# A change to a kernel

A Trainium2 kernel in raw Bass. Each change is traced through the code before it is run; then its result is given, and at the end why.

## The inputs

From the reference program:

~~~python
kernel_name = 'mk_gnn_resnorm_d1_gnn_r8_b59937'
_drawn_inputs = setup_inputs
def setup_inputs(seed: int=0):
    np.random.seed(seed)
    _w = jnp.asarray
    def _rec_inputs():
        import jax
        import jax.numpy as jnp
        _gk = jax.random.key(seed)
        x = 3.989e-05 + 0.1 * jax.random.normal(jax.random.fold_in(_gk, 1), (12500, 64), jnp.float32)
        _s = jax.random.randint(jax.random.fold_in(_gk, 2), (100000,), 0, 12500, jnp.int32)
        _d = jax.random.randint(jax.random.fold_in(_gk, 3), (100000,), 0, 12500, jnp.int32)
        _loop = jnp.arange(12500, dtype=jnp.int32)
        src = jnp.concatenate([_s, _d, _loop])
        dst = jnp.concatenate([_d, _s, _loop])
        _o = jnp.argsort(dst, stable=True)
        src = src[_o]
        dst = dst[_o]
        edge_type_64 = jax.random.randint(jax.random.fold_in(_gk, 12), (212500,), 0, 64, jnp.int32)
        return (x, src, dst, edge_type_64)
    x, src, dst, edge_type_64 = _rec_inputs()
    def _L0_gnn_setup():
        import jax, jax.numpy as jnp
        import numpy as np
        N_HOPS = 2
        NEG_SLOPE = 0.2
        def _hop(emb, head, tail, rel_e, W, N):
            a_input = jnp.concatenate([emb[head], emb[tail]], axis=-1)
            e = jnp.sum(a_input @ W * rel_e, axis=-1)
            e = jax.nn.leaky_relu(e, NEG_SLOPE)
            seg_max = jax.ops.segment_max(e, head, num_segments=N)
            ex = jnp.exp(e - seg_max[head])
            denom = jax.ops.segment_sum(ex, head, num_segments=N)
            alpha = ex / denom[head]
            agg = jax.ops.segment_sum(emb[tail] * alpha[:, None], head, num_segments=N)
            return agg + emb
        key = jax.random.key(seed)
        k1, k2, k3, k4, k5 = jax.random.split(key, 5)
        N, E, D, R = (12500, 200000, 64, 64)
        edge_index = jax.random.randint(k1, (2, E), 0, N, dtype=jnp.int64)
        edge_type = jax.random.randint(k2, (E,), 0, R, dtype=jnp.int64)
        entity_emb = jax.random.normal(k3, (N, D), dtype=jnp.float32) * 0.1
        relation_emb = jax.random.normal(k4, (R, D), dtype=jnp.float32) * 0.1
        W = jax.random.normal(k5, (2 * D, D), dtype=jnp.float32) * 0.1
        return {'edge_index': edge_index, 'edge_type': edge_type, 'entity_emb': entity_emb, 'relation_emb': relation_emb, 'W': W}
    _L0_gnn_all = _L0_gnn_setup()
    _L0_gnn_in = {k: v for k, v in _L0_gnn_all.items() if k in ('relation_emb', 'W')}
    del _L0_gnn_all
    return {'x': x, 'src': src, 'dst': dst, 'edge_type_64': edge_type_64, 'L0_gnn_relation_emb': _L0_gnn_in['relation_emb'], 'L0_gnn_W': _L0_gnn_in['W']}
def setup_inputs(seed=0):
    import zlib
    import numpy as np
    out = dict(_drawn_inputs(seed))
    spreads = {}
    factors = {'L0_gnn_relation_emb': 4.163, 'L0_gnn_W': 4.238}
    for name, (base, spread) in spreads.items():
        noise = np.random.default_rng([zlib.crc32(name.encode()), seed]).standard_normal(out[name].shape)
        drawn = base * np.exp(spread * noise) if base else spread * noise
        out[name] = jnp.asarray(drawn.astype(out[name].dtype))
    for name, factor in factors.items():
        out[name] = (out[name] * factor).astype(out[name].dtype)
    return out
~~~

## The kernel

This version passes the check below. Parts that the changes do not touch are left out, as marked.

~~~python
import concourse.bass as bass
from concourse import mybir
from contextlib import ExitStack
def gnn_kernel(nc, x, src, dst, etype, rel, W, out):
    f32, i32, bf16 = mybir.dt.float32, mybir.dt.int32, mybir.dt.bfloat16
    ALU, ACT, AX = mybir.AluOpType, mybir.ActivationFunctionType, mybir.AxisListType
    L = 128
    N, D = x.shape
    E = src.shape[0]
    T = rel.shape[0]
    HOPS = 2
    NB = -(-(N + 1) // L)
    NP = NB * L
    COLS = -(-E // (L * 64)) * 64
# ... lines 15 to 19 left out
    V = D + 1
    S = V + 1
    RW = D + T + 3
# ... lines 23 to 28 left out
    ctx = ExitStack()
    with ctx:
        def sem(name):
            return ctx.enter_context(nc.semaphore(name))
        def sb(scope, name, shape, dt=f32):
            return scope.enter_context(nc.sbuf_tensor(name, shape, dt))
        def pb(scope, name, shape, dt=f32):
            return scope.enter_context(nc.psum_tensor(name, shape, dt))
        def reached(step, k):
            return not isinstance(step, int) or step >= k
        class Chain:
            def __init__(self, eng, s, start=0, turn=None):
                self.eng, self.sem, self.n, self.base, self.turn = eng, s, start, 0, turn
            def __call__(self, ins):
                ins.then_inc(self.sem, 1)
                self.n += 1
                self.eng.wait_ge(self.sem, self.base + self.n)
                if self.turn is not None:
                    self.eng.sem_inc(self.turn, 1)
        def rounds(eng, chain, n, links, body, peel=1):
            for i in range(peel):
                body(i)
            before = chain.n
            with eng.Fori(peel, n) as i:
                chain.base = (i - peel) * links
                body(i)
                assert chain.n == before + links, chain.n - before
            chain.n, chain.base = before + (n - peel) * links, 0
# ... lines 57 to 63 stand in the diff
        pbase = sb(ctx, "pbase", [L, 1])
        base = sb(ctx, "base", [L, NB])
        cnt = sb(ctx, "cnt", [L, NB])
        startix = sb(ctx, "startix", [L, NB], i32)
        endix = sb(ctx, "endix", [L, NB], i32)
        has = sb(ctx, "has", [L, NB])
        emb = sb(ctx, "emb", [L, NB, D])
        wqp = sb(ctx, "wqp", [D, 2 * T])
        psc_sem, pcar, hf_ok, six_ok = sem("p_scattered"), sem("p_carried"), sem("hf_ok"), sem("six_ok")
        pcarry = sb(ctx, "pcarry", [L, T])
# ... lines 74 to 80 stand in the diff
        hfirst = sb(ctx, "hfirst", [L, 1], i32)
# ... lines 82 to 88 stand in the diff
                table[:, r, :, :, :], iota2[:, 0:width, :].unsqueeze(1).to_broadcast([L, 2, width, 2]),
                digits[:, bass.ds(4 * q, 4)].rearrange("p (a c) -> p a c", c=2).unsqueeze(2).to_broadcast([L, 2, width, 2]),
                ALU.is_equal)
        tables = ExitStack()
        ps = sb(tables, "ps0", [L, NB, T])
        early = ExitStack()
        recc = sb(early, "recc", [L, 3, COLS])
# ... lines 96 to 100 left out
        before = sb(early, "before", [1, RW])
# ... lines 102 to 108 left out
        ZR = COLS // 16
        x_zero = sem("x_zero")
        tqw, node_T, node_e, node_m, node_q = (sem(n) for n in ("tqw", "node_T", "node_e", "node_m", "node_q"))
        hloads, loads, const, wqp_ok = (sem(n) for n in ("hloads", "loads", "const", "wqp_ok"))
        with ExitStack() as s0:
            raw = sb(s0, "raw", [L, 3, KB, L], i32)
            rawf = sb(s0, "rawf", [L, 3, KB, L])
# ... lines 116 to 122 stand in the diff
            pads, rawf_ok, tr_ok, ev_ok, w_tr, w_ev, win_tr, win_ev, lim_ok, lim_tr = (sem(n) for n in (
                "pads", "rawf_ok", "tr_ok", "ev_ok", "w_tr", "w_ev", "win_tr", "win_ev", "lim_ok", "lim_tr"))
            GT = KB // 4 + 1
            full = (KB - 1) * L * L
            rows, rest = divmod(E - full, L)
            NPARTS = 2 + (rest > 0)
            n_loads = 2 * NPARTS + 6
            WC = COLS // 4
            block = s0.enter_context(nc.Block())
            @block.sync
            def _(sp):
# ... lines 134 to 144 left out
                sp.dma_start(w1[0:T, 2, :], rel).then_inc(loads, 16)
# ... lines 146 to 150 left out
            def _(gp):
# ... lines 152 to 156 left out
                nc.gpsimd.memset(onesf[:, :], 1.0).then_inc(pads, 1)
                gp.wait_ge(pads, 6)
                nc.gpsimd.affine_select(out=ident[:, :], in_=onesf[:, :], pattern=[[-1, L]], compare_op=ALU.is_equal,
                                        fill=0.0, base=0, channel_multiplier=1).then_inc(const, 1)
                nc.gpsimd.affine_select(out=trif[:, :], in_=onesf[:, :], pattern=[[1, L]], compare_op=ALU.is_gt,
# ... lines 162 to 168 stand in the diff
                nc.gpsimd.iota(pcol[:, :], pattern=[[0, 1]], base=0, channel_multiplier=1,
                               allow_small_or_imprecise_dtypes=True).then_inc(const, 1)
            @block.tensor
            def _(pe):
                pe.wait_ge(const, 6)
                for n, k in enumerate((2, 0, 1)):
                    pe.wait_ge(rawf_ok, n + 1)
                    for g in range(GT):
# ... lines 177 to 179 left out
                        for t in range(4 * g, min(4 * g + 4, KB)):
                            last = nc.tensor.transpose(psA[m % 4][:, (t % 4) * L:(t % 4 + 1) * L], rawf[:, k, t, :], ident[:, :])
                        last.then_inc(tr_ok, 1)
                pe.wait_ge(loads, 16 * n_loads)
                for k in range(3):
                    last = nc.tensor.transpose(psw[0:D, k * D:(k + 1) * D], w1[:, k, :], ident[0:D, 0:D])
                last.then_inc(w_tr, 1)
                pe.wait_ge(w_ev, 1)
                nc.tensor.matmul(psw[0:D, 0:T], wT[:, 0, :], wT[:, 2, :], start=True, stop=True)
                nc.tensor.matmul(psw[0:D, T:2 * T], wT[:, 1, :], wT[:, 2, :], start=True, stop=True).then_inc(w_tr, 1)
# ... lines 190 to 196 left out
            def _(act):
# ... lines 198 to 205 left out
                nc.scalar.copy(wqp[:, :], psw[0:D, 0:2 * T]).then_inc(wqp_ok, 1)
            @block.vector
            def _(dve):
# ... lines 209 to 223 left out
                for k in range(4):
                    dve.wait_ge(win_tr, k + 1)
                    last = nc.vector.tensor_scalar(t0b[:, k * WC // 4:(k + 1) * WC // 4], psA[k][:, 0:WC // 4], float(NP - L), None, ALU.min)
# ... lines 227 to 234 left out
                nc.vector.tensor_tensor(lim[:, 4:5], lim[:, 2:3], lim[:, 3:4], ALU.mult).then_inc(lim_ok, 1)
# ... lines 236 to 242 left out
        with ExitStack() as s1:
# ... lines 244 to 252 left out
            z_ok, oh_ok, h_used, cnt_ok, pre_ok, stg_ok = (sem(n) for n in ("z_ok", "oh_ok", "h_used", "cnt_ok", "pre_ok", "stg_ok"))
# ... lines 254 to 256 left out
            def _(sp):
                sp.wait_ge(z_ok, 1)
                with sp.Fori(0, ZR) as i:
                    sp.dma_start(xz[:, bass.ds(i * 16 * T, 16 * T)], zeros[:, :]).then_inc(x_zero, 16)
# ... lines 261 to 263 left out
                sp.dma_start(tq[:, D:D + T].rearrange("(b p) d -> p b d", p=L), qs[:, :, :]).then_inc(tqw, 16)
                sp.wait_ge(tqw, 48)
            @block.tensor
            def _(pe):
                def body(i, nodes=False):
                    for u in range(8):
                        q = 8 * i + u
                        pe.wait_ge(oh_ok, q + 1)
                        for c in range(4):
                            last = nc.tensor.matmul(psc[:, 0:NB], pairl[:, u % 4, c // 2, :, c % 2], pairb[:, u % 4, c // 2, :, c % 2],
                                                    start=isinstance(i, int) and i == 0 and u == 0 and c == 0,
                                                    stop=isinstance(i, int) and i == HR - 1 and u == 7 and c == 3)
                        last.then_inc(h_used, 1)
                        if nodes and u == 2:
                            pe.wait_ge(stg_ok, i)
                            pe.sem_inc(pe_turns, 1)
                            nc.tensor.transpose(psE[:, 0, :], stage[:, 0, :], ident[:, :])
                            nc.tensor.transpose(psE[:, 1, :], stage[:, 1, :], ident[:, :]).then_inc(node_T, 1)
                        if nodes and u == 5:
                            pe.wait_ge(node_e, i)
                            nc.tensor.matmul(psQ[:, 0, :], eT[:, 0, :], wqp[:, :], start=True, stop=True)
                            nc.tensor.matmul(psQ[:, 1, :], eT[:, 1, :], wqp[:, :], start=True, stop=True).then_inc(node_m, 1)
# ... lines 286 to 294 left out
            def _(act):
                with act.Fori(1, NB // 2 + 1) as i:
                    b = 2 * i - 2
                    nc.scalar.copy(stage[:, :, :], emb[:, bass.ds(b, 2), :]).then_inc(stg_ok, 1)
# ... lines 299 to 302 left out
                    nc.scalar.copy(ps[:, bass.ds(b, 2), :], psQ[:, 0:2, T:2 * T]).then_inc(node_q, 1)
            @block.vector
            def _(dve):
                link = Chain(dve, dve_links, chain_at["dve"])
                nc.vector.memset(zeros[:, :], 0.0).then_inc(z_ok, 1)
                def body(i):
                    for u in range(8):
                        q = 8 * i + u
                        if reached(q, 4):
                            dve.wait_ge(h_used, q - 3)
                        one_hot(pairl, hl, L, q, u % 4)
                        one_hot(pairb, hb, NB, q, u % 4).then_inc(oh_ok, 1)
# ... lines 315 to 324 left out
        with ExitStack() as s3:
# ... lines 326 to 336 left out
            rankix = sb(s3, "rankix", [L, 4, 8], i32)
            tix = sb(s3, "tix", [L, 2, 16], i32)
            recst = sb(s3, "recst", [L, 4, 8, RW])
            psT = [pb(s3, f"psT{k}", [L, 2, 4, L], bf16) for k in range(2)]
            psU = pb(s3, "psU", [L, 2, 4, L], bf16)
            psS = pb(s3, "psS", [L, 4, L])
# ... lines 343 to 350 stand in the diff
            RR = Q4 // 8
            block = s3.enter_context(nc.Block())
            @block.sync
            def _(sp):
                def windows(i):
                    for u in range(8):
                        q = 8 * i + u
                        if reached(q, 4):
                            sp.wait_ge(rmm_ok, q - 3)
                            sp.sem_inc(sp_turns, 1)
                        t0 = sp.value_load(t0i[0:1, bass.ds(q, 1)], min_val=0, max_val=NP - L)
                        sp.dma_start(win[:, u % 4, 0, :], tq[bass.ds(t0, L), :]).then_inc(win_ok[u % 4], 16)
# ... lines 363 to 368 left out
                with sp.Else():
                    sp.sem_inc(sp_turns, 1)
            @block.gpsimd
            def _(gp):
                def rows_in(q, u):
                    if reached(q, 4):
                        gp.wait_ge(rmm_ok, q - 3)
                        gp.sem_inc(turns, 1)
# ... lines 377 to 381 left out
                def scatter(g, n):
                    gp.wait_ge(row_out, 2 * n + 2)
                    gp.sem_inc(turns, 1)
                    gp.wait_ge(grp_ok, n + 1)
                    gp.sem_inc(turns, 1)
# ... lines 387 to 390 left out
                def both(i):
                    for h in range(2):
                        gp.wait_ge(tix_ok, 2 * i + h + 1)
                        gp.sem_inc(turns, 1)
# ... lines 395 to 418 left out
            def _(dve):
                link = Chain(dve, dve_links, chain_at["dve"])
                def counts(q, u):
                    dve.wait_ge(h_ok, q + 1)
                    if reached(q, 1):
                        dve.wait_ge(r_ok, q)
                    nc.vector.tensor_tensor(ring_r[:, u % 4, :, :], psH[:, :, 0:NB],
                                            ring_r[:, (u - 1) % 4, 3:4, :].to_broadcast([L, 4, NB]), ALU.add).then_inc(r_ok, 1)
                def priors(q, u):
                    dve.wait_ge(same_ok, q + 1)
                    nc.vector.scalar_tensor_tensor(prior[:, u % 2, :, :], psS[:, :, :], 2.0,
                                                   trib[:, :].unsqueeze(1).to_broadcast([L, 4, L]),
                                                   ALU.is_equal, ALU.mult).then_inc(s_ok, 1)
                def ranks(q, u, i):
                    g, k = (u // 2) % 4, u % 2
                    if k == 0:
                        if reached(q, 8):
                            dve.wait_ge(scat[g], OUT * (i + u // 8))
                            dve.sem_inc(dve_turns, 1)
                        nc.vector.tensor_copy(recst[:, g, :, TAIL:RW], recc[:, :, bass.ds(4 * q, 8)].rearrange("p k c -> p c k"))
                    dve.wait_ge(g_ok, q + 1)
# ... lines 440 to 442 left out
                    nc.vector.tensor_reduce(rank[:, :], masked[:, :, :], AX.X, ALU.add).then_inc(m_ok, 1)
                    dve.wait_ge(m_ok, q + 1)
                    last = nc.vector.tensor_copy(rankix[:, g, 4 * k:4 * k + 4], rank[:, :])
                    if k == 1:
                        last.then_inc(grp_ok, 1)
                def body(i):
                    for u in range(8):
                        q = 8 * i + u
                        if u % 4 == 0:
                            if reached(q, 8):
                                dve.wait_ge(rmm_ok, q - 4)
                                dve.sem_inc(dve_turns, 1)
                            nc.vector.tensor_copy(tix[:, u // 4, :], recc[:, 0, bass.ds(4 * q, 16)]).then_inc(tix_ok, 1)
                        one_hot(pairl, hl, L, q, u % 4)
                        one_hot(pairb, hb, NB, q, u % 4)
                        one_hot(pairt, ub, L, q, u % 4).then_inc(oh2, 1)
                        if reached(q, 1):
                            counts(q - 1, u - 1)
                        if reached(q, 2):
                            priors(q - 2, u - 2)
                        if reached(q, 3):
                            ranks(q - 3, u - 3, i)
# ... lines 465 to 473 left out
            def _(pe):
                def pair(table, u, c):
                    return table[:, u % 4, c // 2, :, c % 2]
                def flip(q, u):
# ... lines 478 to 480 left out
                    for c in range(4):
                        nc.tensor.transpose(psT[u % 2][:, 0, c, :], pair(pairl, u, c), identb[:, :])
                        nc.tensor.transpose(psT[u % 2][0:NB, 1, c, :], pair(pairb, u, c), identb[:, :])
                        last = nc.tensor.transpose(psU[:, 0, c, :], pair(pairt, u, c), identb[:, :])
                    last.then_inc(t_ok, 1)
                def hist(q, u):
                    if reached(q, 1):
                        pe.wait_ge(r_ok, q)
                    for c in range(4):
                        for b in range(c + 1):
                            last = nc.tensor.matmul(psH[:, c, 0:NB], pair(pairl, u, b), pair(pairb, u, b), start=b == 0, stop=b == c)
                    last.then_inc(h_ok, 1)
                def same(q, u):
# ... lines 494 to 496 left out
                    for c in range(4):
                        nc.tensor.matmul(psS[:, c, :], oTb[:, u % 4, c, :], oTb[:, u % 4, c, :], start=True, stop=False)
                        last = nc.tensor.matmul(psS[:, c, :], oTc[:, u % 4, c, :], oTc[:, u % 4, c, :], start=False, stop=True)
                    last.then_inc(same_ok, 1)
                def rows_of(q, u, n, fit):
                    pe.wait_ge(win_ok[u % 4], (16 if fit else 64) * n)
                    if reached(q, 2):
                        pe.wait_ge(row_out, q - 1)
                    for c in range(4):
                        last = nc.tensor.matmul(psR[u % 2][:, c, :], oTt[:, u % 4, c, :], win[:, u % 4, 0 if fit else c, :], start=True, stop=True)
                    last.then_inc(rmm_ok, 1)
                def candidates(q, u):
                    pe.wait_ge(s_ok, q + 1)
                    pe.wait_ge(r_ok, q + 1)
                    if reached(q, 1):
                        pe.wait_ge(m_ok, q)
                    for c in range(4):
                        r = ring_r[:, u % 4, c - 1, :] if c else ring_r[:, (u - 1) % 4, 3, :]
                        nc.tensor.matmul(psG[:, c, 0:NB], oTf[:, u % 4, c, :], r, start=True, stop=False)
                        last = nc.tensor.matmul(psG[:, c, 0:NB], prior[:, u % 2, c, :], pair(pairb, u, c), start=False, stop=True)
                    last.then_inc(g_ok, 1)
                def program(fit):
                    def body(i):
                        for u in range(8):
                            q = 8 * i + u
                            flip(q, u)
                            hist(q, u)
                            if reached(q, 1):
                                same(q - 1, u - 1)
                                rows_of(q - 1, u - 1, 2 * i + (u - 1) // 4 + 1, fit)
                            if reached(q, 2):
                                candidates(q - 2, u - 2)
# ... lines 529 to 542 left out
            def _(act):
                def rows_out(q, u, i):
                    g, k = (u // 2) % 4, u % 2
                    act.wait_ge(rmm_ok, q + 1)
                    if k == 0 and reached(q, 8):
                        act.wait_ge(scat[g], OUT * (i + u // 8))
                    nc.scalar.copy(recst[:, g, 4 * k:4 * k + 4, 0:D + T], psR[u % 2][:, :, :]).then_inc(row_out, 1)
                def body(i):
                    for u in range(8):
                        q = 8 * i + u
                        act.wait_ge(t_ok, q + 1)
                        if reached(q, 4):
                            act.wait_ge(g_ok, q - 3)
                            act.wait_ge(rmm_ok, q - 3)
                        nc.scalar.copy(oTb[:, u % 4, :, :], psT[u % 2][:, 0, :, :])
                        nc.scalar.copy(oTc[:, u % 4, :, :], psT[u % 2][0:NB, 1, :, :])
                        nc.scalar.copy(oTf[:, u % 4, :, :], psT[u % 2][:, 0, :, :])
                        nc.scalar.copy(oTt[:, u % 4, :, :], psU[:, 0, :, :]).then_inc(oT_ok, 1)
                        if reached(q, 2):
                            rows_out(q - 2, u - 2, i)
# ... lines 563 to 569 left out
        seg_sum, cut_ok, cutT_ok = sem("seg_sum"), sem("cut_ok"), sem("cutT_ok")
        with ExitStack() as s4:
            hff = sb(s4, "hff", [L, 3])
            rl = sem("rl")
# ... lines 574 to 591 left out
            def _(dve):
# ... lines 593 to 603 left out
                link(nc.vector.tensor_copy(res[:, :, :], emb[:, :, :]))
                chain_at["dve"] = link.n
        tables.close()
        J = 16
        B = COLS // J
# ... lines 609 to 614 stand in the diff
        xl = [sem(f"xl{k}") for k in range(2)]
        so = [sem(f"so{k}") for k in range(2)]
        tl_ok, tlT_ok, aw2_ok, ex2_ok, cv_ok, cvT_ok, fx, d_ok, e2_ok, fix_ok, sq_ok, sqr_ok, row_ok, sr_ok, out_ok, y_ok = (sem(n) for n in (
            "tl_ok", "tlT_ok", "aw2_ok", "ex2_ok", "cv_ok", "cvT_ok", "fx", "d_ok", "e2_ok", "fix_ok", "sq_ok", "sqr_ok", "row_ok", "sr_ok", "out_ok", "y_ok"))
        e_new, T_new, eT_new, m_new, p_new = (sem(n) for n in ("e_new", "T_new", "eT_new", "m_new", "p_new"))
        lots0 = NB // 7
        rows_ok = [sem(f"rows_ok{g}") for g in range(NB // 7)]
        NG = 7
        NS = NB // NG
        for hop in range(HOPS):
            with ExitStack() as s6:
                ix = sb(s6, f"ix{hop}", [L, 4, J], i32)
                sorted_rows = hop == 0
                G = sb(s6, f"G{hop}", [L, 4, J, RW if sorted_rows else D + T])
                Xb = sb(s6, f"Xb{hop}", [L, 2, J, T])
# ... lines 630 to 637 stand in the diff
                dd = sb(s6, f"dd{hop}", [L, J])
                aw = sb(s6, f"aw{hop}", [L, 2, 2, J])
                ew = sb(s6, f"ew{hop}", [L, 2, 2, J])
                WR = sb(s6, f"WR{hop}", [L, V, J + 1])
                AE = sb(s6, f"AE{hop}", [L, 2, V, J + 1])
                ST = sb(s6, f"ST{hop}", [L, 2, V, J + 1])
                OR = sb(s6, f"OR{hop}", [L, 2, J, S])
# ... lines 645 to 653 left out
                hb0 = hop * B
                hr0 = hop * BR
                xv = x_head.rearrange("(p j) t -> p j t", p=L)
                sv = states.rearrange("(p j) t -> p j t", p=L)
                @block.sync
                def _(sp):
# ... lines 660 to 686 stand in the diff
                    with sp.Fori(1, BR - 1) as i:
                        body(i)
                    body(BR - 1, True)
                    store(B - 2, 2, 0)
                    store(B - 1, 3, 0)
                    for k in range(2):
                        sp.wait_ge(so[k], 16 * (B // 2) * (hop + 1))
# ... lines 694 to 701 stand in the diff
                            gp.sem_inc(turns, 1)
                        p = u % 2
                        nc.gpsimd.tensor_tensor(dif[:, p, 1:J], G[:, u, 1:J, HEAD], G[:, u, 0:J - 1, HEAD], ALU.subtract)
                        link(nc.gpsimd.tensor_tensor(dif[:, p, 0:1], G[:, u, 0:1, HEAD], G[:, (u - 1) % 4, J - 1:J, HEAD], ALU.subtract))
                        link(nc.gpsimd.tensor_tensor(dif[:, p, :], dif[:, p, :], dif[:, p, :], ALU.mult))
                        link(nc.gpsimd.tensor_scalar(dif[:, p, :], dif[:, p, :], -1.0, 1.0, ALU.mult, ALU.add))
                        link(nc.gpsimd.tensor_scalar(kn[:, p, 0, :], dif[:, p, :], 0.0, None, ALU.max))
                        link(nc.gpsimd.tensor_scalar(kn[:, p, 1, :], kn[:, p, 0, :], -NEG, NEG, ALU.mult, ALU.add))
                        at = bass.ds(b * J, J)
                        nc.gpsimd.tensor_copy(keep[:, at], kn[:, p, 0, :])
# ... lines 712 to 723 stand in the diff
                            gp.wait_ge(ix_ok, b + 1)
                            gp.sem_inc(turns, 1)
                            for j in range(J):
                                nc.gpsimd.indirect_dma_start(
                                    G[:, u, j, :], None, tq, bass.IndirectOffsetOnAxis(ap=ix[:, u, j:j + 1], axis=0),
                                    bounds_check=NP - 1, oob_is_err=False).then_inc(gath[u], 16)
                    if sorted_rows:
# ... lines 731 to 737 stand in the diff
                        pe.wait_ge(cut_ok, 1)
                        nc.tensor.transpose(psx[0:S, 0:L], cut[:, :], ident[:, :]).then_inc(cutT_ok, 1)
                @block.scalar
# ... lines 741 to 746 stand in the diff
                        nc.scalar.copy(KE[:, u % 2, :, 1:J + 1],
                                       keep[:, bass.ds(b * J, J)].unsqueeze(1).to_broadcast([L, T, J])).then_inc(pin_ok, 1)
                    def weigh(b, u):
                        act.wait_ge(a_ok, hb0 + b + 1)
                        nc.scalar.activation(ew[:, u % 2, :, :], aw[:, u % 2, :, :], ACT.Exp).then_inc(m_set, 1)
                        act.wait_ge(m_set, hb0 + b + 1)
                        nc.scalar.copy(AE[:, u % 2, :, 1:J + 1],
                                       ew[:, u % 2, 0:1, :].to_broadcast([L, V, J])).then_inc(ae_ok, 1)
                    def pack(b, u, i):
                        act.wait_ge(st_ok, hb0 + b + 1)
                        if reached(b, 2):
# ... lines 758 to 775 stand in the diff
                @block.vector
                def _(dve):
                    link = Chain(dve, dve_links, chain_at["dve"])
                    def stage_ix(b, u):
# ... lines 780 to 802 stand in the diff
                                                          Mx[:, u, 0:1], ALU.add, ALU.max))
                        link(nc.vector.tensor_tensor(dd[:, :], Mx[:, u, 0:J], neg[:, bass.ds(b * J, J)], ALU.add))
                        nc.vector.tensor_tensor(aw[:, p, 0, :], dd[:, :], Mx[:, u, 1:J + 1], ALU.subtract)
                        nc.vector.tensor_tensor(aw[:, p, 1, :], el[:, :], Mx[:, u, 1:J + 1], ALU.subtract).then_inc(a_ok, 1)
# ... lines 807 to 814 stand in the diff
                        flat = lambda a: a[:, p, :, :].rearrange("p t j -> p (t j)")
                        nc.vector.tensor_tensor_scan(flat(ST), flat(AE), WR[:, :, :].rearrange("p t j -> p (t j)"),
                                                     0.0, ALU.mult, ALU.add).then_inc(st_ok, 1)
                        dve.wait_ge(st_ok, hb0 + b + 1)
                    def body(i, last=False):
                        for u in range(4):
# ... lines 821 to 826 stand in the diff
                    stage_ix(0, 0)
                    stage_ix(1, 1)
                    nc.vector.memset(Mx[:, 3, :], NEG)
                    nc.vector.memset(ST[:, 1, :, :], 0.0)
                    for k in range(2):
# ... lines 832 to 840 stand in the diff
                        assert link.n == before + LINKS, link.n - before
                    link.n, link.base = before + (BR - 2) * LINKS, 0
                    body(BR - 1, True)
                    sums(B - 1, 3)
# ... lines 845 to 847 left out
                    if sorted_rows:
# ... lines 849 to 855 left out
                        nc.vector.tensor_copy(cut[:, :], m1[:, 3:4].to_broadcast([L, S])).then_inc(cut_ok, 1)
# ... lines 857 to 859 left out
            with ExitStack() as s7:
# ... lines 861 to 886 left out
                def _(pe):
# ... lines 888 to 893 left out
                    if not final:
                        for g in range(NS):
# ... lines 896 to 898 left out
                            for k in range(NG):
                                last = nc.tensor.transpose(psE[0:D, k, :], emb[:, g * NG + k, :], ident[:, :])
                            last.then_inc(T_new, 1)
# ... lines 902 to 904 left out
                            for k in range(NG):
                                last = nc.tensor.matmul(psQ[g % 2][:, k, :], eTn[:, g % 2, k, :], wqp[:, :], start=True, stop=True)
                            last.then_inc(m_new, 1)
                @block.scalar
                def _(act):
# ... lines 910 to 919 left out
                    def tables_out(g):
# ... lines 921 to 926 left out
                        nc.scalar.copy(pn[:, part(g), :], psQ[g % 2][:, 0:NG, T:2 * T]).then_inc(p_new, 1)
# ... lines 928 to 973 left out
                def _(dve):
# ... lines 975 to 1001 left out
                    def flat(a, g):
                        return a[:, part(g), :].rearrange("p b d -> p (b d)")
# ... lines 1004 to 1013 left out
                    def unit(g, lot):
                        dve.wait_ge(sr_ok, lot + 1)
                        link(nc.vector.reciprocal(st[:, 0, part(g)], st[:, 2, part(g)]))
                        last = nc.vector.tensor_tensor(emb[:, part(g), :], emb[:, part(g), :], over(0, g), ALU.mult)
# ... lines 1018 to 1088 left out
~~~

## The check

Each version is built for the chip and then run in the instruction-level simulator with its race detector on. The run must end, and the outputs must be finite and agree with the reference within bounds. A version can fail by a data race, a semaphore race, a deadlock, NaN or inf, wrong values, a read of memory that it has not written, or a refusal by the build. The simulator fills memory that was never written with NaN and refuses most reads of bytes that still belong to an earlier tile. The race detector takes semaphore waits and drains, with what follows from them, as order. Queue order serves between TensorE's matmuls and transposes, except in the row-tile case below; on another engine it does not order a compute instruction's write after an earlier compute instruction's read, whatever the distance. It also counts as data races, when nothing orders them, two engines on one PSUM bank and 32-partition quadrant, reads included; two matmuls from different row tiles of one tiling mode into one bank and quadrant; and two Pool instructions in which different Q7 cores both read or both write the same 16 partitions, the cores being counted from each operand's start partition. A wait on an engine's compute instruction covers its earlier compute instructions. Most reads of SBUF or PSUM bytes last written under another tensor's name are refused, padding included.

## Change 1, to the kernel above

~~~diff
--- before.py
+++ after.py
@@ -57,7 +57,7 @@
         ident = sb(ctx, "ident", [L, L])
         identb = sb(ctx, "identb", [L, L], bf16)
         pcol = sb(ctx, "pcol", [L, 1])
-        iotaf = sb(ctx, "iotaf", [L, T])
+        iotap = sb(ctx, "iotap", [L, T, 2], bf16)
         trif = sb(ctx, "trif", [L, L])
         trib = sb(ctx, "trib", [L, L], bf16)
         onesf = sb(ctx, "onesf", [L, L])
@@ -74,7 +74,7 @@
         tail_state = sb(ctx, "tail_state", [L, S])
         tmp3 = sb(ctx, "tmp3", [L, NB])
         tails = sb(ctx, "tails", [L, COLS], i32)
-        types = sb(ctx, "types", [L, COLS])
+        types = sb(ctx, "types", [L, COLS], bf16)
         keep = sb(ctx, "keep", [L, COLS])
         neg = sb(ctx, "neg", [L, COLS])
         fixix = sb(ctx, "fixix", [L, 1], i32)
@@ -82,7 +82,7 @@
         cutT = sb(ctx, "cutT", [S, L])
         res = sb(ctx, "res", [L, NB, D])
         dve_links, act_links, pe_links, pool_links = (sem(n) for n in ("dve_links", "act_links", "pe_links", "pool_links"))
-        turns, pe_turns = sem("pool_turns"), sem("pe_turns")
+        turns, pe_turns, sp_turns = sem("pool_turns"), sem("pe_turns"), sem("sp_turns")
         chain_at = {"dve": 0, "act": 0, "pool": 0}
         def one_hot(table, digits, width, q, r):
             return nc.vector.tensor_tensor(
@@ -116,7 +116,7 @@
             w1 = sb(s0, "w1", [D, 3, D])
             wT = sb(s0, "wT", [D, 3, D])
             lim = sb(s0, "lim", [L, 8])
-            headi, digit = tails, types[:, :].bitcast(i32)
+            headi, digit = tails, res[:, :, :].rearrange("p b d -> p (b d)")[:, 0:COLS].bitcast(i32)
             t0b, uf = keep[:, 0:Q4], neg
             psA = [pb(s0, f"psA{k}", [L, 4 * L]) for k in range(4)]
             psw = pb(s0, "psw", [L, 4 * L])
@@ -162,7 +162,7 @@
                                         fill=0.0, base=0, channel_multiplier=-1).then_inc(const, 1)
                 nc.gpsimd.iota(iota2[:, :, :], pattern=[[1, L], [0, 2]], base=0, channel_multiplier=0,
                                allow_small_or_imprecise_dtypes=True).then_inc(const, 1)
-                nc.gpsimd.iota(iotaf[:, :], pattern=[[1, T]], base=0, channel_multiplier=0,
+                nc.gpsimd.iota(iotap[:, :, :], pattern=[[1, T], [0, 2]], base=0, channel_multiplier=0,
                                allow_small_or_imprecise_dtypes=True).then_inc(const, 1)
                 nc.gpsimd.iota(pbase[:, :], pattern=[[0, 1]], base=0, channel_multiplier=COLS,
                                allow_small_or_imprecise_dtypes=True).then_inc(const, 1)
@@ -343,8 +343,8 @@
             psG = pb(s3, "psG", [L, 4, L])
             psH = pb(s3, "psH", [L, 4, L])
             psR = [pb(s3, f"psR{k}", [L, 4, D + T]) for k in range(2)]
-            oh2, t_ok, h_ok, same_ok, g_ok, oT_ok, r_ok, s_ok, m_ok, grp_ok, tix_ok, rmm_ok, row_out, sp_turns, dve_turns = (sem(n) for n in (
-                "oh2", "t_ok", "h_ok", "same_ok", "g_ok", "oT_ok", "r_ok", "s_ok", "m_ok", "grp_ok", "tix_ok", "rmm_ok", "row_out", "sp_turns", "dve_turns"))
+            oh2, t_ok, h_ok, same_ok, g_ok, oT_ok, r_ok, s_ok, m_ok, grp_ok, tix_ok, rmm_ok, row_out, dve_turns = (sem(n) for n in (
+                "oh2", "t_ok", "h_ok", "same_ok", "g_ok", "oT_ok", "r_ok", "s_ok", "m_ok", "grp_ok", "tix_ok", "rmm_ok", "row_out", "dve_turns"))
             win_ok = [sem(f"win_ok{k}") for k in range(4)]
             scat = [sem(f"scat{k}") for k in range(4)]
             OUT = 8 * 16
@@ -609,6 +609,7 @@
         BR = B // 4
         ix_ok, pin_ok, a_ok, ae_ok, gfree, st_ok, or_ok, m_set, z_set = (sem(n) for n in (
             "ix_ok", "pin_ok", "a_ok", "ae_ok", "gfree", "st_ok", "or_ok", "m_set", "z_set"))
+        pex_ok, u_ok = sem("pex_ok"), sem("u_ok")
         gath = [sem(f"gath{k}") for k in range(4)]
         recl = [sem(f"recl{k}") for k in range(4)]
         seg_ok, prevh = sem("seg_ok"), sem("prevh")
@@ -630,8 +631,8 @@
                 Pin = sb(s6, f"Pin{hop}", [L, 2, T, J + 1])
                 KE = sb(s6, f"KE{hop}", [L, 2, T, J + 1])
                 Pex = sb(s6, f"Pex{hop}", [L, 2, T, J + 1])
-                U = sb(s6, f"U{hop}", [L, J, T])
-                OHt = sb(s6, f"OHt{hop}", [L, J, T])
+                U = sb(s6, f"U{hop}", [L, 2, J, T])
+                OHt = sb(s6, f"OHt{hop}", [L, J // 2, T, 2], bf16)
                 er = sb(s6, f"er{hop}", [L, J])
                 el = sb(s6, f"el{hop}", [L, J])
                 Mx = sb(s6, f"Mx{hop}", [L, 4, J + 1])
@@ -660,27 +661,30 @@
                     def load(b, u, i):
                         if reached(b, 2):
                             sp.wait_ge(pin_ok, hb0 + b - 1)
+                            sp.sem_inc(sp_turns, 1)
                         sp.dma_start(Xb[:, u % 2, :, :], xv[:, bass.ds(b * J, J), :]).then_inc(xl[u % 2], 16)
                     def store(b, u, i):
                         sp.wait_ge(or_ok, hb0 + b + 1)
+                        sp.sem_inc(sp_turns, 1)
                         sp.dma_start(sv[:, bass.ds(b * J, J), :], OR[:, u % 2, :, :]).then_inc(so[u % 2], 16)
                     def records(b, u):
                         if reached(b, 4):
                             sp.wait_ge(gfree, hb0 + b - 3)
-                            sp.wait_ge(seg_ok, b - 2)
+                            sp.sem_inc(sp_turns, 1)
                         sp.dma_start(G[:, u % 4, :, :], rv[:, bass.ds(b * J, J), :]).then_inc(recl[u % 4], 16)
-                    load(0, 0, 0)
                     if sorted_rows:
                         sp.dma_start(G[:, 3, J - 1, TAIL:RW], rec[0:EP, :].rearrange("(p j) k -> p j k", p=L)[:, 0, TAIL:RW]).then_inc(prevh, 16)
-                        records(0, 0)
-                        records(1, 1)
+                        for b in range(3):
+                            records(b, b)
+                    for b in range(3):
+                        load(b, b, 0)
                     def body(i, last=False):
                         for u in range(4):
                             b = 4 * i + u
-                            if not (last and u == 3):
-                                load(b + 1, u + 1, i)
-                            if sorted_rows and not (last and u >= 2):
-                                records(b + 2, u + 2)
+                            if not (last and u >= 1):
+                                load(b + 3, u + 3, i)
+                                if sorted_rows:
+                                    records(b + 3, u + 3)
                             if reached(b, 2):
                                 store(b - 2, u - 2, i)
                     body(0)
@@ -694,8 +698,25 @@
                 @block.gpsimd
                 def _(gp):
                     link = Chain(gp, pool_links, turn=turns)
-                    def segments(b, u, i):
-                        gp.wait_ge(recl[u], 16 * (i + 1))
+                    def tail_logits(b, u):
+                        gp.wait_ge(pex_ok, b + 1)
+                        gp.sem_inc(turns, 1)
+                        if reached(b, 2):
+                            gp.wait_ge(a_ok, b - 1)
+                            gp.sem_inc(turns, 1)
+                        nc.gpsimd.tensor_tensor(U[:, u % 2, :, :], Pex[:, u % 2, :, 1:J + 1].rearrange("p t j -> p j t"),
+                                                G[:, u % 4, :, D:D + T], ALU.add).then_inc(u_ok, 1)
+                    def weighted(b, u):
+                        gp.wait_ge(m_set, b + 1)
+                        gp.sem_inc(turns, 1)
+                        if reached(b, 1):
+                            gp.wait_ge(st_ok, b)
+                            gp.sem_inc(turns, 1)
+                        nc.gpsimd.tensor_tensor(WR[:, 0:D, 1:J + 1], G[:, u % 4, :, 0:D].rearrange("p j f -> p f j"),
+                                                ew[:, u % 2, 1:2, :].to_broadcast([L, D, J]), ALU.mult).then_inc(gfree, 1)
+                    def segments(b, step, i):
+                        u = step % 4
+                        gp.wait_ge(recl[u], 16 * (i + step // 4 + 1))
                         gp.sem_inc(turns, 1)
                         if reached(b, 1):
                             gp.wait_ge(seg_ok, b)
@@ -712,12 +733,18 @@
                         nc.gpsimd.tensor_copy(neg[:, at], kn[:, p, 1, :])
                         nc.gpsimd.tensor_copy(tails[:, at], G[:, u, :, TAIL])
                         nc.gpsimd.tensor_copy(types[:, at], G[:, u, :, TYPE]).then_inc(seg_ok, 1)
-                    def body(i):
+                    def from_records(i, last=False):
                         for u in range(4):
                             b = 4 * i + u
-                            if sorted_rows:
-                                segments(b, u, i)
-                                continue
+                            if reached(b, 1):
+                                weighted(b - 1, u - 1)
+                            if not (last and u >= 2):
+                                segments(b + 2, u + 2, i)
+                            if not (last and u == 3):
+                                tail_logits(b + 1, u + 1)
+                    def gathers(i):
+                        for u in range(4):
+                            b = 4 * i + u
                             if reached(b, 4):
                                 gp.wait_ge(gfree, hb0 + b - 3)
                                 gp.sem_inc(turns, 1)
@@ -731,7 +758,14 @@
                         nc.gpsimd.iota(jota[:, :], pattern=[[1, COLS]], base=0, channel_multiplier=0,
                                        allow_small_or_imprecise_dtypes=True).then_inc(seg_sum, 1)
                         gp.wait_ge(prevh, 16)
-                    rounds(gp, link, BR, 20 if sorted_rows else 0, body)
+                        segments(0, 0, 0)
+                        segments(1, 1, 0)
+                        tail_logits(0, 0)
+                        rounds(gp, link, BR - 1, 20, from_records)
+                        from_records(BR - 1, True)
+                        weighted(B - 1, 3)
+                    else:
+                        rounds(gp, link, BR, 0, gathers)
                 if sorted_rows:
                     @block.tensor
                     def _(pe):
@@ -741,6 +775,8 @@
                 def _(act):
                     def pin(b, u, i):
                         act.wait_ge(xl[u % 2], 16 * (hr0 * 2 + 2 * i + u // 2 + 1))
+                        if reached(b, 2):
+                            act.wait_ge(pex_ok, hb0 + b - 1)
                         if sorted_rows:
                             act.wait_ge(seg_ok, b + 1)
                         nc.scalar.copy(Pin[:, u % 2, :, 1:J + 1], Xb[:, u % 2, :, :].rearrange("p j t -> p t j"))
@@ -758,18 +794,22 @@
                             act.wait_ge(so[u % 2], 16 * (hr0 * 2 + 2 * i + u // 2))
                         nc.scalar.copy(OR[:, u % 2, :, 0:V], ST[:, u % 2, :, 1:J + 1].rearrange("p f j -> p j f"))
                         nc.scalar.copy(OR[:, u % 2, :, V], Mx[:, u % 4, 1:J + 1]).then_inc(or_ok, 1)
-                    def body(i):
+                    def body(i, last=False):
                         for u in range(4):
                             b = 4 * i + u
-                            pin(b, u, i)
                             if reached(b, 1):
                                 weigh(b - 1, u - 1)
+                            if not (last and u >= 2):
+                                pin(b + 2, u + 2, i)
                             if reached(b, 2):
                                 pack(b - 2, u - 2, i)
                     act.wait_ge(z_set, hop + 1)
+                    pin(0, 0, 0)
+                    pin(1, 1, 0)
                     body(0)
-                    with act.Fori(1, BR) as i:
+                    with act.Fori(1, BR - 1) as i:
                         body(i)
+                    body(BR - 1, True)
                     weigh(B - 1, 3)
                     pack(B - 2, 2, BR - 1)
                     pack(B - 1, 3, BR - 1)
@@ -780,23 +820,30 @@
                         if sorted_rows:
                             return
                         nc.vector.tensor_copy(ix[:, u % 4, :], tails[:, bass.ds(b * J, J)]).then_inc(ix_ok, 1)
-                    def logits(b, u, i):
+                    def expand(b, u):
                         p, pp = u % 2, (u - 1) % 2
                         dve.wait_ge(pin_ok, hb0 + b + 1)
+                        if reached(b, 1):
+                            dve.wait_ge(pex_ok, hb0 + b)
                         link(nc.vector.tensor_copy(Pin[:, p, :, 0:1],
                                                    Pex[:, pp, :, J:J + 1] if reached(b, 1) else pcarry[:, :].unsqueeze(2)))
                         flat = lambda a: a[:, p, :, :].rearrange("p t j -> p (t j)")
-                        nc.vector.tensor_tensor_scan(flat(Pex), flat(KE), flat(Pin), 0.0, ALU.mult, ALU.add)
-                        link(nc.vector.tensor_tensor(OHt[:, :, :], iotaf[:, :].unsqueeze(1).to_broadcast([L, J, T]),
-                                                     types[:, bass.ds(b * J, J)].unsqueeze(2).to_broadcast([L, J, T]), ALU.is_equal))
+                        nc.vector.tensor_tensor_scan(flat(Pex), flat(KE), flat(Pin), 0.0, ALU.mult, ALU.add).then_inc(pex_ok, 1)
+                    def logits(b, u, i):
+                        p = u % 2
+                        link(nc.vector.tensor_tensor(OHt[:, :, :, :], iotap[:, :, :].unsqueeze(1).to_broadcast([L, J // 2, T, 2]),
+                                                     types[:, bass.ds(b * J, J)].rearrange("p (a c) -> p a c", c=2).unsqueeze(2).to_broadcast([L, J // 2, T, 2]),
+                                                     ALU.is_equal))
                         if sorted_rows:
-                            dve.wait_ge(recl[u], 16 * (i + 1))
+                            dve.wait_ge(u_ok, b + 1)
                         else:
                             dve.wait_ge(gath[u], 16 * J * (i + 1))
-                        link(nc.vector.tensor_tensor(U[:, :, :], Pex[:, p, :, 1:J + 1].rearrange("p t j -> p j t"),
-                                                     G[:, u, :, D:D + T], ALU.add))
-                        link(nc.vector.tensor_tensor(U[:, :, :], U[:, :, :], OHt[:, :, :], ALU.mult))
-                        link(nc.vector.tensor_reduce(er[:, :], U[:, :, :], AX.X, ALU.add))
+                            dve.wait_ge(pex_ok, hb0 + b + 1)
+                            link(nc.vector.tensor_tensor(U[:, p, :, :], Pex[:, p, :, 1:J + 1].rearrange("p t j -> p j t"),
+                                                         G[:, u, :, D:D + T], ALU.add))
+                        sums_of = U[:, p, :, :].rearrange("p (a c) t -> p a c t", c=2)
+                        link(nc.vector.tensor_tensor(sums_of, sums_of, OHt[:, :, :, :].rearrange("p a t c -> p a c t"), ALU.mult))
+                        link(nc.vector.tensor_reduce(er[:, :], U[:, p, :, :], AX.X, ALU.add))
                         link(nc.vector.scalar_tensor_tensor(el[:, :], er[:, :], 0.2, er[:, :], ALU.mult, ALU.max))
                         link(nc.vector.tensor_copy(Mx[:, u, 0:1], Mx[:, (u - 1) % 4, J:J + 1]))
                         link(nc.vector.tensor_tensor_scan(Mx[:, u, 1:J + 1], neg[:, bass.ds(b * J, J)], el[:, :],
@@ -807,8 +854,9 @@
                     def sums(b, u):
                         p, pp = u % 2, (u - 1) % 2
                         dve.wait_ge(ae_ok, hb0 + b + 1)
-                        nc.vector.tensor_tensor(WR[:, 0:D, 1:J + 1], G[:, u % 4, :, 0:D].rearrange("p j f -> p f j"),
-                                                ew[:, p, 1:2, :].to_broadcast([L, D, J]), ALU.mult).then_inc(gfree, 1)
+                        if not sorted_rows:
+                            nc.vector.tensor_tensor(WR[:, 0:D, 1:J + 1], G[:, u % 4, :, 0:D].rearrange("p j f -> p f j"),
+                                                    ew[:, p, 1:2, :].to_broadcast([L, D, J]), ALU.mult).then_inc(gfree, 1)
                         nc.vector.tensor_copy(WR[:, D, 1:J + 1], ew[:, p, 1, :])
                         link(nc.vector.tensor_copy(WR[:, :, 0:1], ST[:, pp, :, J:J + 1]))
                         dve.wait_ge(gfree, hb0 + b + 1)
@@ -821,6 +869,8 @@
                             b = 4 * i + u
                             if not (last and u >= 2):
                                 stage_ix(b + 2, u + 2)
+                            if not (last and u == 3):
+                                expand(b + 1, u + 1)
                             logits(b, u, i)
                             if reached(b, 1):
                                 sums(b - 1, u - 1)
@@ -832,9 +882,10 @@
                         nc.vector.memset(KE[:, k, :, 0:1], 0.0)
                         link(nc.vector.memset(AE[:, k, :, 0:1], 0.0))
                     nc.vector.memset(dd[:, 0:1], 0.0).then_inc(z_set, 1)
+                    expand(0, 0)
                     body(0)
                     before = link.n
-                    LINKS = 4 * 10
+                    LINKS = 4 * (9 if sorted_rows else 10)
                     with dve.Fori(1, BR - 1) as i:
                         link.base = (i - 1) * LINKS
                         body(i)
~~~

### Trace

1. Hunks in order.
- `iotaf` [L,T] f32 becomes `iotap` [L,T,2] bf16.
- `types` becomes bf16.
- `sp_turns` moves from s3 to the outer scope.
- The s0 scratch `digit` moves from `types` to the first COLS words of `res`.
- Pool's iota fills `iotap`.
- New semaphores `pex_ok` and `u_ok`.
- `U` gets two slots; `OHt` becomes [L,J/2,T,2] bf16.
- SP runs three blocks ahead; the `seg_ok` wait in `records` goes.
- Pool gains `tail_logits` and `weighted`; its hop 0 body is reordered; hop 1 keeps `gathers`.
- ACT pins two blocks ahead with a `pex_ok` wait.
- DVE's `logits` is split into `expand` and `logits`; `sums` keeps the G product only in hop 1; `LINKS` is 36 or 40.

2. Sizes. COLS = 1664, J = 16, B = 104, BR = 26, NB = 98. `types` loses 3328 bytes per partition, `iotap` keeps 256, `U` gains 4096, `OHt` loses 2048. The total falls by 1280 bytes. `res` has 6272 words per partition, enough for `digit`.

3. Names. Does `digit` leave foreign bytes? It is a view of `res`, and `types` is first written under its own name by `segments`: `nc.gpsimd.tensor_copy(types[:, at], G[:, u, :, TYPE])`. `res` is later filled whole by `tensor_copy(res[:, :, :], emb[:, :, :])`. Lines that use `digit` in s0 are left out; any other use of `res` there cannot be seen. The iota count on `const` is unchanged, so `pe.wait_ge(const, 6)` still matches. Type numbers 0 to 63 are exact in bf16.

4. Shapes of the one-hot. `iotap` unsqueezed is [L,1,64,2], broadcast to [L,8,64,2]; `types` is [L,16] to [L,8,2] to [L,8,1,2], broadcast alike. `sums_of` is [L,8,2,64], with j = 2a+c, and `OHt` viewed `p a c t` picks the same j and t. The reduce stays fp32 in `U`. The view matches.

5. New Pool operands. `tail_logits` adds [L,16,64] views of Pex and G into U; `weighted` multiplies [L,64,16] views into WR columns 1:17. All are SBUF, fp32, partitions 0 to 127, three dims at most. The Trainium skill's GPSIMD page bars PSUM, which these operands avoid, and each core works on its own 16 partitions, so no cross-core access arises.

6. SP at the start of hop 0. Does `records(3)` overwrite slot 3 while `segments(0)` still reads `G[:, (u - 1) % 4, J - 1:J, HEAD]` from the prevh load? `reached(3, 4)` is false, so there is no gfree wait. But SP first passes `load(2)`, with `pin_ok >= 1`, and `load(3)`, with `pin_ok >= 2`. `pin(0)` waits `seg_ok >= 1`, the last increment of `segments(0)`, which had waited prevh. `load(b + 3, ...)` standing before `records(b + 3, ...)` closes it, prevh's DMA write included.

7. G later. `records(4)` waits gfree >= 1, from Pool's `weighted(0)`. Slot 0 was also read by `segments(0)`, by `segments(1)` (previous HEAD) and by `tail_logits(0)`, all earlier on Pool: the prefix holds them, and `weighted(0)` is in trip 1. Middle: `records(b)` waits gfree >= b-3, so `weighted(b-4)`; `segments(b-3)` stood in trip b-5 and `weighted(b-4)` in trip b-3. DVE no longer reads G in hop 0. The dropped `seg_ok` wait is therefore covered.

8. DMA counts. `segments(b+2, u+2)` has step 2 to 5; slot step%4 and target 16(i+step//4+1). Block 6 (i=1, step 2): 32 on recl[2], right. Block 8 (i=1, step 4): 48 on recl[0], right. One load per recl slot is in flight, because gfree implies that the older wait was passed. `pin(b+2)` waits 16(2i+u//2+1) with shifted u; block 4 (i=0, u=4): 48 on xl[0], the third load there. `load(b)` waits `pin(b-2)`, again one in flight.

9. Pex, Pin, KE. `pin(b)` waits `pex_ok >= hb0+b-1`, that is scan b-2, the last reader of its slot. DVE writes Pin column 0 after `pex_ok >= hb0+b`. Scan b overwrites `Pex[b%2]`, last read by `tail_logits(b-2)` on Pool; `logits(b-2)` had waited `u_ok >= b-1` before `expand(b)`. The copy from Pex by `expand(b-1)` is linked. In hop 1 the U add waits its own scan's pex_ok and is linked. Closed.

10. U. `tail_logits(b)` waits `a_ok >= b-1`, so `logits(b-2)` has finished its product and reduce. It waits `pex_ok >= b+1` for data, and G's block b was waited for by `segments(b)` earlier on Pool. DVE multiplies after `u_ok >= b+1`. Types for block b reach DVE through `pin_ok >= b+1`, since `pin(b)` waits `seg_ok >= b+1`.

11. WR and ew. `weighted(b)` waits exp b by `m_set >= b+1`, and `st_ok >= b`, the scan that last read WR. DVE meanwhile writes row D and column 0, bytes that Pool does not touch. The scan waits `gfree >= hb0+b+1`. Can ACT's exp b+2 overwrite ew while Pool still reads it? The scan of b follows gfree, and `pack(b)` waits st_ok before `weigh(b+2)`. No.

12. DVE hazards on el and dd. `logits(b)` rewrites `el` after the unlinked `aw` read of b-1. Between them stands the linked one-hot into `OHt` at the head of `logits(b)`, whose wait covers earlier instructions. `OHt` is rewritten after links that follow its product.

13. Deadlock, trip b in hop 0. DVE: expand(b+1), logits(b), sums(b-1). ACT: weigh(b-1), pin(b+2), pack(b-2). Pool: weighted(b-1), segments(b+2), tail(b+1). SP: load(b+3), records(b+3), store(b-2).
 - expand(b+1) needs pin(b+1), in ACT trip b-1; that needs scan b-1, segments(b+1) in Pool trip b-1, and load(b+1) in SP trip b-2. Segments(b+1) stands behind weighted(b-2), which needs exp b-2 (first in ACT trip b-1) and scan b-3 of sums. records(b+1) needs weighted(b-3), Pool trip b-2.
 - logits(b) needs tail(b), Pool trip b-1, which needs expand(b) and logits(b-2), both earlier.
 - sums(b-1) needs weigh(b-1) and weighted(b-1), which need logits(b-1) and older sums.
 Every edge goes back. Start: pin(0) and pin(1) need segments 0 and 1, which run before `tail_logits(0)`; pin(2) needs expand(0) and segments(2). No cycle.

14. Ends and link counts. SP last trip loads and records block 103 only (u=0). ACT pins 102 and 103, Pool segments 102 and 103, tail up to 103, then `weighted(B - 1, 3)`. Pool links: 5 per segment, 20 a trip; `rounds` over 25 peels one, and Fori runs 24, then the last body uses integers. DVE sorted: expand 1, logits 7, sums 1, so 9; hop 1 has one more, 10. Both asserts hold.

15. gfree is raised by Pool in hop 0 and DVE in hop 1. Do the increments mix? Each hop is its own s6 scope, all 104 hop 0 increments are awaited by DVE's sums, and hop 1 waits start above hb0 = 104 with the s7 work between. `sp_turns` merely moved, and no printed line waits on it.

16. Weighing. No fault was found. The riskiest access is the early `records(3)` into slot 3, closed by the `pin_ok` wait of `load(2)`/`load(3)` ahead of it; next is Pool's U write, closed by `gp.wait_ge(a_ok, b - 1)`. What remains open is the left-out use of `res` and `digit`. The forecast is a pass.

Verdict before the run: it passes the check (chance of passing: 86 in 100).

### Result

The version passed the check.

## Why change 1 passed

A near version deadlocked:

~~~text
DeadlockException: Deadlock detected!
simulate(): machine quiescent with 11 timeline(s) still parked — deadlock:
  Core 0: PL waits for SP, SP waits for ACT, ACT waits for PL.
  The program has branches, so an instruction said to be still to come may never run.
  Core 0: PL is stuck at I-4734 (EventSemaphore, just before kernel.py:725): prevh (Sem183) is 0 and must be >= 16. SP I-4538 (DMACopy, kernel.py:678) would add 16, but comes 2 instructions after I-4536, where SP is stuck.
[cut]
~~~

From that version to this one:

~~~diff
--- before.py
+++ after.py
@@ -673,10 +673,10 @@
                             sp.sem_inc(sp_turns, 1)
                         sp.dma_start(G[:, u % 4, :, :], rv[:, bass.ds(b * J, J), :]).then_inc(recl[u % 4], 16)
-                    for b in range(3):
-                        load(b, b, 0)
                     if sorted_rows:
                         sp.dma_start(G[:, 3, J - 1, TAIL:RW], rec[0:EP, :].rearrange("(p j) k -> p j k", p=L)[:, 0, TAIL:RW]).then_inc(prevh, 16)
                         for b in range(3):
                             records(b, b)
+                    for b in range(3):
+                        load(b, b, 0)
                     def body(i, last=False):
                         for u in range(4):
~~~

The change lets SP run three blocks ahead, and the order of SP's first instructions could most easily have broken it. `load(2, 2, 0)` satisfies `reached(b, 2)`, so SP stops at `sp.wait_ge(pin_ok, hb0 + b - 1)` until `pin_ok` is 1. ACT's `pin(0, 0, 0)` raises it only after `act.wait_ge(seg_ok, b + 1)`, which Pool's `segments(0, 0, 0)` satisfies. Pool first needs `gp.wait_ge(prevh, 16)`.

In this version the `prevh` DMA and `records(b, b)` for blocks 0 to 2 stand before the loop of loads. None of those three records waits, because `reached(b, 4)` is false. Pool's needs are therefore issued before SP can block.

The near version puts the three loads first. Its message gives the cycle PL, SP, ACT, with `prevh` 0 and SP's I-4538, which would add 16, two instructions after I-4536, where SP is stuck. I-4536 is likely the `pin_ok` wait of `load(2, 2, 0)`; the print is cut before naming it. The rule comes from the code and message: an instruction behind a blocked wait on one queue cannot supply what that wait depends on.

The simulator pass settles nothing about the chip.

The trace in hindsight. One clause is false: step 15 says `sp_turns` "merely moved", but the diff also adds `sp.sem_inc(sp_turns, 1)` in `load`, `store` and `records`. No printed line waits on it, so the verdict is not affected. Step 13 is the deadlock walk, but its start-up account is incomplete: "pin(0) and pin(1) need segments 0 and 1" leaves out that `segments(0, 0, 0)` needs `prevh` and `records(0, 0)`, and that SP must issue them before the `pin_ok` wait in `load(2, 2, 0)`. Step 6 states that wait, yet uses it only for the overwrite of slot 3; step 16 ranks that access riskiest. Recounted, the 1280 bytes saved, the DMA targets 32, 48 and 48, and the 9 and 10 links hold.

Steps 3 and 16 left open the unseen use of `res` and `digit`; the pass settles it for the simulator's check only.

To carry over. When a prefetch is deepened, walk the producer queue from its first instruction and check that every DMA needed to satisfy its first blocking wait, including one-off seeds such as `prevh`, is issued before that wait.
